# A change to a kernel

A Trainium2 kernel in Tile. Each change is traced through the code before it is run; then its result is given, and at the end why.

## The kernel

This version passes the check below.

~~~python
import math
from itertools import chain
import concourse.bass as bass
import concourse.tile as tile
from concourse import mybir, bass_isa
from concourse.masks import make_identity
F32 = mybir.dt.float32
F16 = mybir.dt.float16
BF16 = mybir.dt.bfloat16
I32 = mybir.dt.int32
AF = mybir.ActivationFunctionType
ALU = mybir.AluOpType
AX = mybir.AxisListType
PSUM = bass.MemoryType.PSUM
P = 128
D = 256
S = 1024
NT = S // P
H = 16
HD = 64
NPAIR = H // 2
E = 8
HID = 128
MH = 512
EPS = 1e-5
CX = 4.0
CQK = 8.0
AQK = CX * CQK
CV = 8.0
AV = CX * CV
CWO = 32.0
CW1 = 32.0
CG = 16.0
CW2 = 32.0
SEXP = 1.0 / (16.0 * AQK * AQK)
CM = 1024.0
LOGP = math.log(1024.0)
FILL = 0.85
JOBS = (0.75,)
GP = 4
BLD = 2
BU = 2
BH = 1
BAT = 3
PR = (0, 0, 0)
XP = 1
AP_ = 1
BWO = 1
PLO = 8
HACT = (0, 0, 1)
NPT = 3
BPT = 2
BPK = 4
LT = 1
LV = 5
class Job:
    def __init__(self, prep, comp):
        self.prep, self.comp, self.done = prep, comp, False
class Kernel:
    def __init__(self, tc, a, nb):
        self.tc, self.nc, self.a, self.nb = tc, tc.nc, a, nb
        self.n = 0
        self.fill, self.owed = [], 0.0
        self.jobs, self.job, self.job_owed = [], None, 0.0
    def tile(self, pool, shape, dt, tag, **kw):
        self.n += 1
        return pool.tile(shape, dt, tag=tag, name=f"{tag}_{self.n}", **kw)
    def S_(self):
        return self.tile(self.psS, [P, 1024], F32, "S")
    def C_(self):
        return self.tile(self.psC, [P, 512], F32, "C")
    def F_(self):
        return self.tile(self.psF, [P, 512], F32, "F")
    def run(self):
        tc = self.tc
        with tc.tile_pool(name="const", bufs=1) as self.cp, \
             tc.tile_pool(name="main", bufs=1) as self.mp, \
             tc.tile_pool(name="dram", bufs=1, space=bass.MemoryType.DRAM) as self.dp, \
             tc.tile_pool(name="psS", bufs=2, space=PSUM) as self.psS, \
             tc.tile_pool(name="psA", bufs=1, space=PSUM) as self.psA, \
             tc.tile_pool(name="psF", bufs=2, space=PSUM) as self.psF, \
             tc.tile_pool(name="psC", bufs=1, space=PSUM) as self.psC:
            self.x1d = [self.tile(self.dp, [S, D], F32, f"x1d{b}") for b in range(self.nb)]
            self.gd = self.tile(self.dp, [2 * self.nb, E, S], F32, "gd")
            self.av = self.psA.tile([P, 4, P], F32, tag="av", name="av")
            self.xa, self.h, self.ln1, self.late = {}, {}, {}, []
            with tc.tile_pool(name="setup", bufs=3) as self.sp:
                x0 = {i: self.load_x(0, i) for i in range(2)}
                self.setup_ffn()
                first, rest = self.front(0, x0), self.setup_attention()
                self.jobs += first
                while not first[-1].done:
                    self.job_step()
                self.finish(rest)
                self.add_bo()
            with tc.tile_pool(name="att", bufs=1) as self.ap:
                self.attention()
                self.drain()
                self.finish_jobs(self.jobs[:])
    def push(self, rank, g):
        at = len(self.fill)
        while at and self.fill[at - 1][0] > rank:
            at -= 1
        self.fill.insert(at, (rank, g))
        return g
    def pump(self, budget, job_budget):
        self.owed += budget
        while self.owed > 0 and self.fill:
            self.step()
        self.owed = min(self.owed, 1.0)
        self.job_owed += job_budget
        while self.job_owed > 0 and (self.job or self.jobs):
            self.job_step()
        self.job_owed = min(self.job_owed, 1.0)
    def step(self):
        item = self.fill[0]
        c = next(item[1], None)
        if c is None:
            self.fill.remove(item)
        else:
            self.owed -= c
    def job_step(self):
        if self.job is None:
            self.job = self.jobs.pop(0)
            for _ in self.job.prep:
                pass
        c = next(self.job.comp, None)
        if c is None:
            self.job.done, self.job = True, None
        else:
            self.job_owed -= c
            if self.jobs:
                next(self.jobs[0].prep, None)
    def drain(self, g=None):
        while self.fill and (g is None or any(x[1] is g for x in self.fill)):
            self.step()
    def finish_jobs(self, jobs):
        while not all(j.done for j in jobs):
            self.job_step()
    def finish(self, g):
        for _ in g:
            pass
    def split_w(self, src, scale, col, name, width):
        nc = self.nc
        C = src.shape[1]
        if name is None:
            hi = self.tile(self.sp, [P, C, width], F16, "sph", bufs=2)
            lo = self.tile(self.sp, [P, C, width], F16, "spl", bufs=2)
        else:
            hi = self.cp.tile([P, C, width], F16, tag=name + "h", name=name + "h")
            lo = self.cp.tile([P, C, width], F16, tag=name + "l", name=name + "l")
        def go():
            for c in range(C):
                if col is not None:
                    nc.vector.tensor_scalar(src[:, c, :], src[:, c, :], col[:, c:c + 1], scale, ALU.mult, ALU.mult)
                    nc.scalar.copy(hi[:, c, :], src[:, c, :])
                    nc.vector.tensor_tensor(lo[:, c, :], src[:, c, :], hi[:, c, :], ALU.subtract)
                else:
                    nc.scalar.mul(hi[:, c, :], src[:, c, :], scale)
                    nc.vector.scalar_tensor_tensor(lo[:, c, :], src[:, c, :], scale, hi[:, c, :],
                                                   ALU.mult, ALU.subtract)
                yield 0
        return hi, lo, go()
    def split_to(self, src, scale, col, dram, at):
        C, width = src.shape[1:]
        hi, lo, g = self.split_w(src, scale, col, None, width)
        yield from g
        for i, t in enumerate((hi, lo)):
            self.nc.sync.dma_start(dram[i, :, at:at + C * width].rearrange("p (c n) -> p c n", c=C), t[:])
    def split_now(self, *args):
        hi, lo, g = self.split_w(*args)
        for _ in g:
            pass
        return hi, lo
    def cols(self, ap, n, name):
        t = self.cp.tile([P, n], F32, tag=name, name=name)
        self.nc.sync.dma_start(t[:], ap.rearrange("(c p) -> p c", p=P), allow_slow_non_contiguous=True)
        return t
    def load_w(self, ap, c, width):
        t = self.tile(self.sp, [P, c, width], F32, "wload")
        self.nc.sync.dma_start(t[:], ap.rearrange("(c p) n -> p c n", p=P))
        return t
    def bias_cols(self, w, bcol, scale, base, name):
        nc = self.nc
        n = base.shape[1]
        out = self.cp.tile([P, n], F32, tag=name, name=name)
        ps = self.av[:, 0, :]
        for i in range(n):
            for kc in range(2):
                nc.tensor.matmul(ps[:, i:i + 1], w[:, kc, i * P:(i + 1) * P], bcol[:, kc:kc + 1],
                                 start=(kc == 0), stop=(kc == 1))
        nc.vector.tensor_tensor(out[:], ps[:, :n], base[:], ALU.add)
        nc.vector.tensor_scalar(out[:], out[:], scale, None, ALU.mult)
        return out
    def row_bcast(self, ap, n, name):
        t = self.cp.tile([P, n], F32, tag=name, name=name)
        self.nc.sync.dma_start(t[:], ap.rearrange("(o n) -> o n", o=1).broadcast_to([P, n]))
        return t
    def setup_ffn(self):
        nc, a, cp = self.nc, self.a, self.cp
        self.ident = cp.tile([P, P], F32, tag="ident", name="ident")
        make_identity(nc, self.ident[:])
        gw = self.tile(self.sp, [P, 2, E], F32, "gwl", bufs=1)
        nc.sync.dma_start(gw[:], a["gW"].rearrange("(c p) n -> p c n", p=P))
        self.rs = self.row_bcast(a["rs"], 1, "rs")
        wf = self.tile(self.sp, [P, E + 1, 512], F32, "wf", bufs=1)
        for kc in range(2):
            nc.sync.dma_start(wf[:, :E, kc * HID:(kc + 1) * HID],
                              a["W1f"][:, kc * P:(kc + 1) * P, :].rearrange("e p h -> p e h"))
            nc.sync.dma_start(wf[:, E, kc * HID:(kc + 1) * HID], a["Ws1"][kc * P:(kc + 1) * P, :])
        self.b1 = cp.tile([P, E + 1], F32, tag="b1f", name="b1f")
        nc.sync.dma_start(self.b1[:, :E], a["b1f"].rearrange("e p -> p e"), allow_slow_non_contiguous=True)
        nc.sync.dma_start(self.b1[:, E:], a["bs1"].rearrange("(p o) -> p o", o=1), allow_slow_non_contiguous=True)
        nc.sync.dma_start(wf[:, :E, 2 * HID:], a["W2f"].rearrange("e p n -> p e n"))
        nc.sync.dma_start(wf[:, E, 2 * HID:], a["Ws2"])
        b2 = self.tile(self.sp, [E + 1, 1, D], F32, "b2f", bufs=1)
        nc.sync.dma_start(b2[:E, 0, :], a["b2f"])
        nc.sync.dma_start(b2[E:E + 1, 0, :], a["bs2"].rearrange("(o n) -> o n", o=1))
        self.gw = self.split_now(gw, CW1, None, "gw", E)
        self.wfs = cp.tile([P, E + 1, 2, 512], F16, tag="wfs", name="wfs")
        for e in range(E + 1):
            nc.scalar.mul(self.wfs[:, e, 0, :], wf[:, e, :], CW1)
            nc.vector.scalar_tensor_tensor(self.wfs[:, e, 1, :], wf[:, e, :], CW1, self.wfs[:, e, 0, :],
                                           ALU.mult, ALU.subtract)
        self.b2h = cp.tile([E + 1, D], F16, tag="b2h", name="b2h")
        self.b2l = cp.tile([E + 1, D], F16, tag="b2l", name="b2l")
        nc.scalar.mul(self.b2h[:], b2[:, 0, :], CW2)
        nc.vector.scalar_tensor_tensor(self.b2l[:], b2[:, 0, :], CW2, self.b2h[:], ALU.mult, ALU.subtract)
        self.rank = cp.tile([P, NT, E], F32, tag="rank", name="rank")
        nc.gpsimd.iota(self.rank[:], [[0, NT], [-1, E]], base=E, channel_multiplier=0,
                       allow_small_or_imprecise_dtypes=True)
        self.gth = cp.tile([E + 1, S], F16, tag="gth", name="gth")
        self.gtl = cp.tile([E + 1, S], F16, tag="gtl", name="gtl")
        nc.gpsimd.memset(self.gth[:], CG)
        nc.gpsimd.memset(self.gtl[:], 0.0)
    def setup_attention(self):
        nc, a, cp = self.nc, self.a, self.cp
        self.mk = cp.tile([1, 2, P], F16, tag="mk", name="mk")
        nc.gpsimd.memset(self.mk[:], 0.0)
        nc.gpsimd.memset(self.mk[:, 0, P - 1:P], -999.0)
        nc.gpsimd.memset(self.mk[:, 1, 0:1], 1.0 / SEXP)
        self.V = []
        for i in range(2):
            t = cp.tile([P, NT, 2, 129], F16, tag=f"V{i}", name=f"V{i}")
            nc.gpsimd.memset(t[:, :, :, 64:65], 1.0)
            self.V.append(t)
        yield 0
        self.wqd = self.tile(self.dp, [NPAIR, P, 3, 2, 2, P], F16, "wqd")
        self.bqkv = []
        for i, n in enumerate("qkv"):
            s = self.cols(a[f"ln{n}_s"], 2, f"ln{n}s")
            bc = self.cols(a[f"ln{n}_b"], 2, f"ln{n}b")
            base = self.cols(a[f"b{n}"], NPAIR, f"b{n}base")
            w = self.load_w(a[f"W{n}"], 2, H * HD)
            bias = self.bias_cols(w, bc, AQK if i < 2 else AV, base, f"bias{n}")
            yield 0
            hi, lo, g = self.split_w(w, CQK if i < 2 else CV, s, None, H * HD)
            yield from g
            for l, t in enumerate((hi, lo)):
                for kc in range(2):
                    nc.sync.dma_start(self.wqd[:, :, i, l, kc].rearrange("c p n -> p c n"),
                                      t[:, kc].rearrange("p (c n) -> p c n", c=NPAIR))
            self.bqkv.append(bias)
        self.wod = self.tile(self.dp, [2, P, 8 * D], F16, "wod")
        w = self.load_w(a["Wo"], 8, D)
        self.bo = self.row_bcast(a["bo"], D, "bo")
        bv = self.tile(self.sp, [P, NPAIR, P], F32, "bvb", bufs=1)
        nc.vector.tensor_copy(bv[:], self.bqkv[2][:].unsqueeze(2).to_broadcast([P, NPAIR, P]))
        ps = self.av[:, 2:4, :].rearrange("p a b -> p (a b)")
        for c in range(NPAIR):
            nc.tensor.matmul(ps, bv[:, c, :], w[:, c, :], start=(c == 0), stop=(c == NPAIR - 1))
        nc.vector.scalar_tensor_tensor(self.bo[:], ps, 1.0 / AV, self.bo[:], ALU.mult, ALU.add)
        yield from self.split_to(w, CWO, None, self.wod, 0)
        s = self.cols(a["lnm_s"], 2, "lnms")
        bc = self.cols(a["lnm_b"], 2, "lnmb")
        base = self.cols(a["b1"], 4, "b1base")
        w = self.load_w(a["W1"], 2, MH)
        self.mb1 = self.bias_cols(w, bc, 1.0, base, "mb1")
        hi, lo, g = self.split_w(w, CW1, s, "mw1", MH)
        yield from g
        self.mw1 = hi, lo
        w = self.load_w(a["W2"], 4, D)
        hi, lo, g = self.split_w(w, CW2, None, "mw2", D)
        yield from g
        self.mw2 = hi, lo
        self.mb2 = self.row_bcast(a["b2"], D, "mb2")
    def stats(self, x, mv, r, twice=False):
        nc = self.nc
        for t in range(4):
            st = self.tile(self.mp, [P, 6], F32, "bst", bufs=2)
            nc.vector.bn_stats(st[:], x[:, t, :])
            nc.vector.bn_aggr(mv[:, t, :], st[:])
            if t % 2:
                yield 0
        k = 2 if twice else 1
        v = self.tile(self.mp, [P, 4, 2], F32, "var", bufs=2)[:, :, :k]
        nc.vector.tensor_scalar(v[:, :, 0], mv[:, :, 1], EPS, None, ALU.add)
        if twice:
            nc.vector.scalar_tensor_tensor(v[:, :, 1], v[:, :, 0], EPS, mv[:, :, 1], ALU.mult, ALU.add)
        o = r[:, :, :k]
        u = self.tile(self.mp, [P, 4, 2], F32, "rsq", bufs=2)[:, :, :k]
        nc.vector.tensor_scalar(o.bitcast(I32), v.bitcast(I32), 1, None, ALU.logical_shift_right)
        nc.vector.tensor_scalar(o.bitcast(I32), o.bitcast(I32), -1, 0x5f3759df, ALU.mult, ALU.add)
        for _ in range(3):
            nc.vector.tensor_tensor(u, o, o, ALU.mult)
            nc.vector.scalar_tensor_tensor(u, u, -0.5, v, ALU.mult, ALU.mult)
            nc.vector.scalar_tensor_tensor(o, u, 1.5, o, ALU.add, ALU.mult)
        nc.vector.tensor_scalar(o[:, :, k - 1], o[:, :, k - 1], CX, None, ALU.mult)
        yield 0
    def ln_tiles(self, name, bufs=2):
        return (self.tile(self.mp, [P, 4, 2], F32, name + "mv", bufs=bufs),
                self.tile(self.mp, [P, 4, 2], F32, name + "r", bufs=bufs))
    def transposed(self, x, mv, r, xt, dma):
        nc = self.nc
        for g in range(0, 4, 2):
            xn = self.tile(self.mp, [P, 2, D], F32, "ld", bufs=BLD)
            for t in range(2):
                i = g + t
                nc.vector.tensor_scalar(xn[:, t, :], x[:, i, :], mv[:, i, 0:1], r[:, i:i + 1],
                                        ALU.subtract, ALU.mult)
            if dma:
                st = self.tile(self.mp, [P, 2, 2, D], F16, "xs", bufs=2)
                nc.scalar.copy(st[:, :, 0], xn[:])
                (nc.gpsimd if XP else nc.vector).tensor_tensor(st[:, :, 1], xn[:], st[:, :, 0], ALU.subtract)
                nc.sync.dma_start_transpose(xt[:, g:g + 2].rearrange("p t i c -> p (t i) c"),
                                            st[:].rearrange("p t i c -> p (t i c)"))
            else:
                ps = self.F_()
                pv = ps[:].rearrange("p (t k c) -> p t k c", t=2, k=2)
                for t in range(2):
                    for kc in range(2):
                        nc.tensor.transpose(pv[:, t, kc, :], xn[:, t, kc * P:(kc + 1) * P], self.ident[:])
                nc.scalar.copy(xt[:, g:g + 2, 0:2, :], pv)
                nc.vector.tensor_tensor(xt[:, g:g + 2, 2:4, :], pv, xt[:, g:g + 2, 0:2, :], ALU.subtract)
            yield 0
    def half_tile(self):
        return self.tile(self.mp, [P, 4, 4, P], F16, "xF", bufs=2)
    def mm3(self, out, wh, wl, xh, xl, first=True, last=True):
        mm = self.nc.tensor.matmul
        mm(out, wh, xh, start=first, stop=False)
        mm(out, wh, xl, start=False, stop=False)
        mm(out, wl, xh, start=False, stop=last)
    def router(self, xt, slot, half):
        nc, wk = self.nc, self.mp
        gh, gl = self.gw
        n = 4
        ps = self.F_()
        for t in range(n):
            o = ps[:, t * E:(t + 1) * E]
            for kc in range(2):
                self.mm3(o, xt[:, t, kc, :], xt[:, t, 2 + kc, :], gh[:, kc, :], gl[:, kc, :],
                         first=(kc == 0), last=(kc == 1))
        def new(tag):
            return self.tile(wk, [P, n, E], F32, tag)[:]
        def new1(tag):
            return self.tile(wk, [P, n], F32, tag)[:]
        rank = self.rank[:, :n]
        sc = new("sc")
        nc.scalar.activation(sc, ps[:, :n * E].rearrange("p (t e) -> p t e", e=E), AF.Exp, scale=-1.0 / (CX * CW1))
        nc.vector.tensor_scalar(sc, sc, 1.0, None, ALU.add)
        nc.vector.reciprocal(sc, sc)
        nc.vector.tensor_scalar(sc, sc, self.rs[:], None, ALU.mult)
        yield 0
        tops, ones = [], []
        cur = sc
        for i in range(2):
            m = new1(f"top{i}")
            nc.vector.tensor_reduce(m, cur, AX.X, ALU.max)
            eq = new("eq")
            nc.vector.tensor_tensor(eq, cur, m.unsqueeze(2).to_broadcast([P, n, E]), ALU.is_equal)
            nc.vector.tensor_tensor(eq, eq, rank, ALU.mult)
            f = new1("first")
            nc.vector.tensor_reduce(f, eq, AX.X, ALU.max)
            oh = new(f"oh{i}")
            nc.vector.tensor_tensor(oh, rank, f.unsqueeze(2).to_broadcast([P, n, E]), ALU.is_equal)
            tops.append(m)
            ones.append(oh)
            if i == 0:
                nxt = new("sc2")
                nc.vector.scalar_tensor_tensor(nxt, oh, -1e30, sc, ALU.mult, ALU.add)
                cur = nxt
            yield 0
        den = new1("den")
        nc.vector.tensor_tensor(den, tops[0], tops[1], ALU.add)
        nc.vector.reciprocal(den, den)
        nc.vector.tensor_scalar(den, den, CG, None, ALU.mult)
        g = new("gates")
        for i in range(2):
            nc.vector.tensor_tensor(tops[i], tops[i], den, ALU.mult)
            nc.vector.tensor_tensor(ones[i], ones[i], tops[i].unsqueeze(2).to_broadcast([P, n, E]), ALU.mult)
        nc.vector.tensor_tensor(g, ones[0], ones[1], ALU.add)
        yield 0
        gt = self.tile(wk, [E, 512], F32, "ld", bufs=BLD)
        ps = self.F_()
        for t in range(4):
            nc.tensor.transpose(ps[:E, t * P:(t + 1) * P], g[:, t, :], self.ident[:])
        o = slice(half * 512, half * 512 + 512)
        nc.scalar.copy(gt[:], ps[:E, :])
        nc.sync.dma_start(self.gd[slot, :, o], gt[:])
        nc.scalar.copy(self.gth[:E, o], gt[:])
        nc.vector.tensor_tensor(self.gtl[:E, o], gt[:], self.gth[:E, o], ALU.subtract)
        yield 0
    def ffn(self, x, slot, half, burst, before=None, after=None):
        nc, wk = self.nc, self.mp
        mm = nc.tensor.matmul
        xt = None
        def prep():
            nonlocal xt
            mv, r = self.ln_tiles("f")
            yield from self.stats(x(), mv, r)
            xt = self.half_tile()
            yield from self.transposed(x(), mv, r[:, :, 0], xt, not burst)
            yield from self.router(xt, slot, half)
        def first(q, out):
            qs = slice(half * 512 + q * 256, half * 512 + q * 256 + 256)
            u = self.tile(wk, [P, E + 1, 256], F32, "u", bufs=BU)
            ts = slice(q * 2, q * 2 + 2)
            for es in ((0, 1, 2, 3), (4, 5, 6, 7), (8,)) if burst else ((0, 1), (2, 3), (4, 5), (6, 7), (8,)):
                ps = self.S_() if burst else self.F_()
                for i, e in enumerate(es):
                    o = ps[:, i * 256:i * 256 + 256]
                    for kc in range(2):
                        ks = slice(kc * HID, (kc + 1) * HID)
                        self.mm3(o.rearrange("p (t c) -> p t c", t=2), self.wfs[:, e, 0, ks], self.wfs[:, e, 1, ks],
                                 xt[:, ts, kc, :], xt[:, ts, 2 + kc, :], first=(kc == 0), last=(kc == 1))
                    nc.scalar.activation(u[:, e, :], o, AF.Gelu if burst else AF.Identity, bias=self.b1[:, e:e + 1],
                                         scale=1.0 / (CX * CW1))
                yield 0.65 * len(es)
            if not burst:
                nc.scalar.activation(u[:], u[:], AF.Gelu)
            hp = self.tile(wk, [P, 2, E + 1, 256], F16, "hp", bufs=BH)
            for g in range(4):
                es = slice(g * 2, g * 2 + 2)
                gb = self.tile(wk, [P, 2, 256], F32, "gb", bufs=2)
                nc.sync.dma_start(gb[:], self.gd[slot, es, qs].unsqueeze(0).broadcast_to([P, 2, 256]))
                (nc.gpsimd if g < GP else nc.vector).tensor_tensor(u[:, es], u[:, es], gb[:], ALU.mult)
                nc.scalar.copy(hp[:, 0, es], u[:, es])
                nc.vector.tensor_tensor(hp[:, 1, es], u[:, es], hp[:, 0, es], ALU.subtract)
                yield 0
            nc.scalar.mul(hp[:, 0, E], u[:, E], CG)
            nc.vector.scalar_tensor_tensor(hp[:, 1, E], u[:, E], CG, hp[:, 0, E], ALU.mult, ALU.subtract)
            out.append(hp)
            yield 0
        def second(q, hp):
            acc = self.C_()
            for e in range(E + 1):
                wh, wl = self.wfs[:, e, 0, 256:], self.wfs[:, e, 1, 256:]
                for t in range(2):
                    ts = slice(t * P, (t + 1) * P)
                    o = acc[:, t * D:(t + 1) * D]
                    mm(o, hp[:, 0, e, ts], wh, start=(e == 0 and t == 0), stop=False, skip_group_check=True)
                    mm(o, hp[:, 0, e, ts], wl, start=False, stop=False, skip_group_check=True)
                    mm(o, hp[:, 1, e, ts], wh, start=False, stop=False, skip_group_check=True)
                    if e == E:
                        tg = slice(half * 512 + q * 256 + t * P, half * 512 + q * 256 + (t + 1) * P)
                        mm(o, self.gth[:, tg], self.b2h[:], start=False, stop=False, skip_group_check=True)
                        mm(o, self.gth[:, tg], self.b2l[:], start=False, stop=False, skip_group_check=True)
                        mm(o, self.gtl[:, tg], self.b2h[:], start=False, stop=True, skip_group_check=True)
                yield 0.65
            xs = x()[:, q * 2:q * 2 + 2, :].rearrange("p t d -> p (t d)")
            nc.vector.scalar_tensor_tensor(xs, acc[:], 0.5 / (CG * CW2), xs, ALU.mult, ALU.add)
        def comp():
            hid = []
            yield from first(0, hid)
            yield from first(1, hid)
            yield from second(0, hid[0])
            yield from second(1, hid[1])
            yield from after()
        return Job(prep(), comp())
    def half_of(self, a, half):
        return a[half * 512:half * 512 + 512].rearrange("(t p) d -> p t d", p=P)
    def load_x(self, b, half):
        x = self.tile(self.mp, [P, 4, D], F32, "x", bufs=2)
        self.nc.sync.dma_start(x[:], self.half_of(self.a["x"][b], half))
        return x
    def front(self, b, xs=None):
        nc = self.nc
        self.ln1[b] = []
        xs = xs or {}
        def job(half):
            def x():
                if half not in xs:
                    xs[half] = self.load_x(b, half)
                return xs[half]
            def after():
                nc.sync.dma_start(self.half_of(self.x1d[b], half), x()[:])
                ln = self.ln_tiles("a", 6)
                self.ln1[b].append(ln)
                yield from self.stats(x(), *ln, True)
                if b == 0:
                    yield from self.front_ln(b, half, x())
            return self.ffn(x, 2 * b, half, b == 0, after=after)
        return [job(0), job(1)]
    def front_ln(self, b, half, x=None):
        nc, mp = self.nc, self.mp
        if half == 0:
            self.h[b] = self.tile(mp, [P, NT, D], F32, "h", bufs=2)
            self.xa[b] = self.tile(mp, [P, NT, 4, P], F16, "xA")
        hs = slice(half * 4, half * 4 + 4)
        h, xa = self.h[b][:, hs], self.xa[b][:, hs]
        if x is None:
            x = h
            nc.sync.dma_start(h, self.half_of(self.x1d[b], half))
        mv, r = self.ln1[b][half]
        yield from self.transposed(x, mv, r[:, :, 1], xa, b > 0)
        for t in range(4):
            nc.vector.tensor_scalar(h[:, t, :], x[:, t, :], mv[:, t, 0:1], r[:, t, 0:1], ALU.subtract, ALU.mult)
        self.late.append(h)
        if b:
            self.add_bo()
        yield 0
    def add_bo(self):
        for h in self.late:
            self.nc.gpsimd.tensor_tensor(h, h, self.bo[:].unsqueeze(1).to_broadcast([P, 4, D]), ALU.add)
        self.late = []
    def project_qk(self, b, p):
        nc = self.nc
        xa = self.xa[b]
        w = self.tile(self.mp, [P, 3, 2, 2, P], F16, "wq", bufs=2)
        nc.sync.dma_start(w[:], self.wqd[p])
        self.wq[b, p] = w
        st = self.staged[b, p] = []
        for i in range(2):
            wh, wl, bias = w[:, i, 0], w[:, i, 1], self.bqkv[i]
            hi = self.tile(self.ap, [P, S], F16, "qk"[i] + "hi", bufs=2 - i)
            lo = self.tile(self.ap, [P, S], F16, "qk"[i] + "lo", bufs=1 + i)
            for g in range(2):
                o = slice(g * 512, g * 512 + 512)
                ps = self.F_()
                for kc in range(2):
                    self.mm3(ps[:].rearrange("p (t c) -> p t c", t=4), wh[:, kc], wl[:, kc],
                             xa[:, g * 4:g * 4 + 4, kc, :], xa[:, g * 4:g * 4 + 4, 2 + kc, :],
                             first=(kc == 0), last=(kc == 1))
                nc.scalar.activation(hi[:, o], ps[:], AF.Identity, bias=bias[:, p:p + 1], scale=1.0)
                nc.vector.scalar_tensor_tensor(lo[:, o], ps[:], bias[:, p:p + 1], hi[:, o], ALU.add, ALU.subtract)
                yield 1.3
            st += [hi, lo]
    def stack(self, b, p, j):
        dma = self.nc.sync.dma_start
        qh, ql, kh, kl = self.staged[b, p]
        r = slice(j * 64, j * 64 + 64)
        A = self.tile(self.ap, [P, S], F16, "A", bufs=2)
        C = self.tile(self.ap, [P, S], F16, "C", bufs=2)
        dma(A[0:64, :], qh[r, :])
        dma(A[64:128, :], ql[r, :])
        dma(C[0:64, :], kh[r, :])
        dma(C[64:128, :], kh[r, :])
        self.stacks[b, p, j] = A, C, qh[r, :], kl[r, :]
    def project_v(self, b, p):
        nc = self.nc
        xa = self.xa[b]
        V = self.V[(b * NPAIR + p) % 2]
        w = self.wq.pop((b, p))
        wh, wl = w[:, 2, 0], w[:, 2, 1]
        for g in range(2):
            ps = self.F_()
            for t in range(4):
                for kc in range(2):
                    self.mm3(ps[:, t * P:(t + 1) * P], xa[:, g * 4 + t, kc, :], xa[:, g * 4 + t, 2 + kc, :], wh[:, kc], wl[:, kc],
                             first=(kc == 0), last=(kc == 1))
            src = ps[:].rearrange("p (t j d) -> p t j d", t=4, j=2)
            vs = V[:, g * 4:g * 4 + 4]
            nc.scalar.copy(vs[:, :, :, 0:64], src)
            nc.vector.tensor_tensor(vs[:, :, :, 65:129], src, vs[:, :, :, 0:64], ALU.subtract)
            yield 1.4
    def att_transposed(self, b, p, att):
        nc = self.nc
        st = self.tile(self.ap, [P, 2, S], F16, "pk", bufs=BPK)
        av = att[:].rearrange("p t d -> p (t d)")
        nc.scalar.copy(st[:, 0], av)
        (nc.gpsimd if AP_ else nc.vector).tensor_tensor(st[:, 1], av, st[:, 0], ALU.subtract)
        aT = self.tile(self.ap, [P, 2, S], F16, "aT", bufs=BAT)
        nc.sync.dma_start_transpose(aT[:].rearrange("p i (t c) -> p (i t) c", c=P), st[:].rearrange("p i k -> p (i k)"))
        self.aT[b, p] = aT[:, 0], aT[:, 1]
        yield 0.3
    def scores(self, i):
        nc, ap = self.nc, self.ap
        mm = nc.tensor.matmul
        b, p, j, t = self.chunks[i]
        A, C, qh, kl = self.stacks[b, p, j]
        qs = slice(t * P, (t + 1) * P)
        ps = self.S_()
        for h in range(2):
            mm(ps[:, h * 512:h * 512 + 512], A[:, qs], C[:, h * 512:h * 512 + 512], start=True, stop=False,
               skip_group_check=True)
        if t == 0:
            mm(ps[:, S - P:], self.mk[:, 1, :], self.mk[:, 0, :], start=False, stop=False, skip_group_check=True)
        for h in range(2):
            mm(ps[:, h * 512:h * 512 + 512], qh[:, qs], kl[:, h * 512:h * 512 + 512], start=False, stop=True,
               skip_group_check=True)
        mx = self.tile(ap, [P, 2], F32, "mx", bufs=4)
        nc.vector.tensor_reduce(mx[:, 0:1], ps[:], AX.X, ALU.max)
        nc.scalar.activation(mx[:, 1:2], mx[:, 0:1], AF.Copy, scale=-SEXP, bias=LOGP)
        pt = self.tile(ap, [P, S], F32, "pt", bufs=BPT)
        nc.scalar.activation(pt[:], ps[:], AF.Exp, bias=mx[:, 1:2], scale=SEXP)
        self.live[i] = pt
    def turned(self, i):
        nc = self.nc
        pt = self.live[i]
        pk = self.tile(self.ap, [P, 2, S], F16, "pk", bufs=BPK)
        if HACT[i % len(HACT)]:
            nc.scalar.copy(pk[:, 0], pt[:])
        else:
            nc.vector.tensor_copy(pk[:, 0], pt[:])
        s = PLO * P
        if PLO:
            nc.gpsimd.tensor_tensor(pk[:, 1, :s], pt[:, :s], pk[:, 0, :s], ALU.subtract)
        if PLO < NT:
            nc.vector.tensor_tensor(pk[:, 1, s:], pt[:, s:], pk[:, 0, s:], ALU.subtract)
        pT = self.tile(self.ap, [P, 2 * NT, P], F16, "pT", bufs=NPT)
        nc.sync.dma_start_transpose(pT[:], pk[:].rearrange("p i k -> p (i k)"))
        self.live[i] = pT
    def values(self, i):
        nc, ap = self.nc, self.ap
        mm = nc.tensor.matmul
        b, p, j, t = self.chunks[i]
        pT = self.live.pop(i)
        V = self.V[(b * NPAIR + p) % 2]
        o = self.av[:, t % 4, :]
        for k in range(NT):
            vhi = V[:, k, j, 0:65]
            mm(o[:, 0:65], pT[:, k, :], vhi, start=(k == 0), stop=False, skip_group_check=True)
            mm(o[:, 0:64], pT[:, k, :], V[:, k, j, 65:129], start=False, stop=False, skip_group_check=True)
            mm(o[:, 0:65], pT[:, NT + k, :], vhi, start=False, stop=(k == NT - 1), skip_group_check=True)
        if t == 0 and j == 0:
            self.att[b, p] = self.tile(ap, [P, NT, P], F32, "at")
        if t % 2:
            w = self.av[:, t % 4 - 1:t % 4 + 1, :]
            rc = self.tile(ap, [P, 2], F32, "rc", bufs=2)
            nc.vector.reciprocal(rc[:], w[:, :, 64])
            nc.vector.tensor_tensor(self.att[b, p][:, t - 1:t + 1, j * 64:j * 64 + 64], w[:, :, 0:64],
                                    rc[:].unsqueeze(2).to_broadcast([P, 2, 64]), ALU.mult)
    def attention(self):
        self.staged, self.stacks, self.aT, self.live, self.att, self.wq = {}, {}, {}, {}, {}, {}
        self.chunks = [(b, p, j, t) for b in range(self.nb) for p in range(NPAIR) for j in range(2)
                       for t in range(NT)]
        N = len(self.chunks)
        self.finish(self.project_qk(0, 0))
        self.finish(self.project_v(0, 0))
        self.stack(0, 0, 0)
        fronts, backs = {}, {}
        for k in range(1, min(3, self.nb)):
            fronts[k] = self.front(k)
            self.jobs += fronts[k]
        for i in range(N + LV):
            if i < N:
                b, p, j, t = self.chunks[i]
                nxt = (b, p + 1) if p + 1 < NPAIR else (b + 1, 0)
                more = nxt[0] < self.nb
                if j == 0 and t == 0:
                    if p + 1 == NPAIR and more:
                        self.finish_jobs(fronts[b + 1])
                        if b - 1 in backs:
                            self.finish_jobs(backs[b - 1])
                        self.push(1, self.front_ln(b + 1, 0))
                        self.push(1, self.front_ln(b + 1, 1))
                    if more:
                        qk = self.push(1, self.project_qk(*nxt))
                if j == 0 and t == 1:
                    self.stack(b, p, 1)
                if j == 0 and t == 6 and more:
                    pv = self.push(3, self.project_v(*nxt))
                if j == 1 and t == 2 and more:
                    self.drain(qk)
                    self.stack(*nxt, 0)
                if j == 1 and t == NT - 1 and more:
                    self.drain(pv)
            if 0 <= i - LT < N:
                with self.tc.high_priority(offset=PR[0]):
                    self.turned(i - LT)
            if i < N:
                with self.tc.high_priority(offset=PR[1]):
                    self.scores(i)
            self.pump(FILL, JOBS[b % len(JOBS)])
            if 0 <= i - LV < N:
                b, p, j, t = self.chunks[i - LV]
                with self.tc.high_priority(offset=PR[2]):
                    self.values(i - LV)
                if t == NT - 1 and j == 1:
                    self.push(2, self.att_transposed(b, p, self.att.pop((b, p))))
                    if p % 2:
                        self.push(2, self.outproj(b, p - 1))
                    if p == NPAIR - 1:
                        backs[b] = self.back(b)
                        self.push(2, self.queue(backs[b]))
                        if b + 3 < self.nb:
                            fronts[b + 3] = self.front(b + 3)
                            self.push(2, self.queue(fronts[b + 3]))
    def outproj(self, b, p):
        nc, mp = self.nc, self.mp
        h = self.h[b]
        w = self.tile(mp, [P, 2, 2, D], F16, "wo", bufs=BWO)
        nc.sync.dma_start(w[:], self.wod[:, :, p * D:p * D + 2 * D].rearrange("i p (c n) -> p i c n", c=2))
        aT = [self.aT.pop((b, p + c)) for c in range(2)]
        for g in range(4):
            ps = self.F_()
            for t in range(2):
                ts = slice((g * 2 + t) * P, (g * 2 + t + 1) * P)
                for c in range(2):
                    self.mm3(ps[:, t * D:(t + 1) * D], aT[c][0][:, ts], aT[c][1][:, ts], w[:, 0, c], w[:, 1, c],
                             first=(c == 0), last=(c == 1))
                yield 0.65
            hv = h[:, g * 2:g * 2 + 2, :].rearrange("p t d -> p (t d)")
            nc.vector.scalar_tensor_tensor(hv, ps[:], 1.0 / (AV * CWO), hv, ALU.mult, ALU.add)
    def queue(self, jobs):
        self.jobs += jobs
        yield 0
    def back(self, b):
        nc, mp = self.nc, self.mp
        h = self.h[b]
        burst = b == self.nb - 1
        def half_h(half):
            return lambda: h[:, half * 4:half * 4 + 4]
        def after(half):
            nc.sync.dma_start(self.half_of(self.a["out"][b], half), half_h(half)())
            yield 0
        return ([self.mlp(b, half, half_h(half)(), burst) for half in range(2)] +
                [self.ffn(half_h(half), 2 * b + 1, half, burst, after=lambda half=half: after(half))
                 for half in range(2)])
    def mlp(self, b, half, h, burst):
        nc, mp = self.nc, self.mp
        w1h, w1l = self.mw1
        w2h, w2l = self.mw2
        xt = None
        def prep():
            nonlocal xt
            mv, r = self.ln_tiles("f")
            yield from self.stats(h, mv, r)
            xt = self.half_tile()
            yield from self.transposed(h, mv, r[:, :, 0], xt, not burst)
            for g in range(0, 4, 2):
                y = self.tile(mp, [P, 2, D], F32, "ld", bufs=BLD)
                nc.sync.dma_start(y[:], self.half_of(self.x1d[b], half)[:, g:g + 2])
                hv = h[:, g:g + 2, :]
                nc.gpsimd.tensor_tensor(hv, hv, y[:], ALU.add)
                nc.gpsimd.tensor_tensor(hv, hv, self.mb2[:].unsqueeze(1).to_broadcast([P, 2, D]), ALU.add)
                yield 0
        def first(q, out):
            ts = slice(q * 2, q * 2 + 2)
            u = self.tile(mp, [P, E + 1, 256], F32, "u", bufs=BU)
            for g in range(2):
                ps = self.F_()
                for i in range(2):
                    c = g * 2 + i
                    cs = slice(c * P, (c + 1) * P)
                    o = ps[:, i * 256:i * 256 + 256]
                    for kc in range(2):
                        self.mm3(o.rearrange("p (t c) -> p t c", t=2), w1h[:, kc, cs], w1l[:, kc, cs],
                                 xt[:, ts, kc, :], xt[:, ts, 2 + kc, :], first=(kc == 0), last=(kc == 1))
                    nc.scalar.activation(u[:, c, :], o, AF.Gelu_apprx_tanh if burst else AF.Identity,
                                         bias=self.mb1[:, c:c + 1], scale=1.0 / (CX * CW1))
                yield 1.3
            if not burst:
                nc.scalar.activation(u[:, :4], u[:, :4], AF.Gelu_apprx_tanh)
            hp = self.tile(mp, [P, 2, E + 1, 256], F16, "hp", bufs=BH)
            nc.scalar.mul(hp[:, 0, :4], u[:, :4], CG)
            nc.vector.scalar_tensor_tensor(hp[:, 1, :4], u[:, :4], CG, hp[:, 0, :4], ALU.mult, ALU.subtract)
            out.append(hp)
            yield 0
        def second(q, hp):
            acc = self.C_()
            for t in range(2):
                ts = slice(t * P, (t + 1) * P)
                for c in range(4):
                    self.mm3(acc[:, t * D:(t + 1) * D], hp[:, 0, c, ts], hp[:, 1, c, ts], w2h[:, c, :], w2l[:, c, :],
                             first=(c == 0), last=(c == 3))
                yield 1.3
            hv = h[:, q * 2:q * 2 + 2, :].rearrange("p t d -> p (t d)")
            nc.vector.scalar_tensor_tensor(hv, acc[:], 1.0 / (CG * CW2), hv, ALU.mult, ALU.add)
        def comp():
            hid = []
            yield from first(0, hid)
            yield from first(1, hid)
            yield from second(0, hid[0])
            yield from second(1, hid[1])
        return Job(prep(), comp())
_MAP = {"x": "L0_attn_x", "gW": "L0_ffn_gate_W", "W1f": "L0_ffn_W1", "b1f": "L0_ffn_b1", "W2f": "L0_ffn_W2",
        "b2f": "L0_ffn_b2", "Ws1": "L0_ffn_Ws1", "bs1": "L0_ffn_bs1", "Ws2": "L0_ffn_Ws2", "bs2": "L0_ffn_bs2",
        "rs": "L0_ffn_route_scale"}
for _n in ("lnq_s", "lnq_b", "Wq", "bq", "lnk_s", "lnk_b", "Wk", "bk", "lnv_s", "lnv_b", "Wv", "bv", "Wo", "bo",
           "lnm_s", "lnm_b", "W1", "b1", "W2", "b2"):
    _MAP[_n] = "L0_attn_" + _n
def kernel(**inputs):
    import numpy as _np
    import concourse.bacc as _bacc
    from concourse.bass_utils import run_bass_kernel_spmd as _run
    nc = _bacc.Bacc("TRN2", target_bir_lowering=False, num_devices=1)
    arrays, aps = {}, {}
    for short, name in _MAP.items():
        v = _np.ascontiguousarray(inputs[name])
        if v.ndim == 0:
            v = v.reshape(1)
        arrays[f"in_{name}_dram"] = v
        aps[short] = nc.dram_tensor(f"in_{name}_dram", v.shape, mybir.dt.from_np(v.dtype), kind="ExternalInput").ap()
    shape = arrays["in_L0_attn_x_dram"].shape
    aps["out"] = nc.dram_tensor("out_0_dram", shape, F32, kind="ExternalOutput").ap()
    with tile.TileContext(nc, schedule_with_timeline_sim=True) as tc:
        Kernel(tc, aps, shape[0]).run()
    r = _run(nc, [arrays], core_ids=[0])
    return r.results[0]["out_0_dram"]
~~~

## The check

Each version is built for the chip and then run in the instruction-level simulator with its race detector on. The run must end, and the outputs must be finite and agree with the reference within bounds. A version can fail by a data race, a semaphore race, a deadlock, NaN or inf, wrong values, a read of memory that it has not written, or a refusal by the build. The simulator fills memory that was never written with NaN and refuses most reads of bytes that still belong to an earlier tile. Tile gives a tile its slot at its first write; tiles of one tag take their slots in the order in which the code first writes them, while other ready work may be reordered; a deadlock over slots is found when the kernel is built.

## Change 1, to the kernel above

~~~diff
--- before.py
+++ after.py
@@ -35,6 +35,7 @@
 SEXP = 1.0 / (16.0 * AQK * AQK)
 CM = 1024.0
 LOGP = math.log(1024.0)
+EV = 0
 FILL = 0.85
 JOBS = (0.75,)
 GP = 4
@@ -54,14 +55,15 @@
 LT = 1
 LV = 5
 class Job:
-    def __init__(self, prep, comp):
-        self.prep, self.comp, self.done = prep, comp, False
+    def __init__(self, quarters, prep, first, second, after=None, dep=None):
+        self.quarters, self.prep, self.first, self.second = quarters, prep, first, second
+        self.after, self.dep, self.done = after, dep, False
 class Kernel:
     def __init__(self, tc, a, nb):
         self.tc, self.nc, self.a, self.nb = tc, tc.nc, a, nb
         self.n = 0
         self.fill, self.owed = [], 0.0
-        self.jobs, self.job, self.job_owed = [], None, 0.0
+        self.jobs, self.job_owed, self.runner, self.idle = [], 0.0, self.run_jobs(), True
     def tile(self, pool, shape, dt, tag, **kw):
         self.n += 1
         return pool.tile(shape, dt, tag=tag, name=f"{tag}_{self.n}", **kw)
@@ -89,14 +91,14 @@
                 self.setup_ffn()
                 first, rest = self.front(0, x0), self.setup_attention()
                 self.jobs += first
-                while not first[-1].done:
-                    self.job_step()
+                self.finish_jobs(first)
                 self.finish(rest)
                 self.add_bo()
             with tc.tile_pool(name="att", bufs=1) as self.ap:
                 self.attention()
                 self.drain()
                 self.finish_jobs(self.jobs[:])
+                self.finish_jobs(self.last)
     def push(self, rank, g):
         at = len(self.fill)
         while at and self.fill[at - 1][0] > rank:
@@ -109,7 +111,7 @@
             self.step()
         self.owed = min(self.owed, 1.0)
         self.job_owed += job_budget
-        while self.job_owed > 0 and (self.job or self.jobs):
+        while self.job_owed > 0 and not (self.idle and not self.jobs):
             self.job_step()
         self.job_owed = min(self.job_owed, 1.0)
     def step(self):
@@ -120,17 +122,41 @@
         else:
             self.owed -= c
     def job_step(self):
-        if self.job is None:
-            self.job = self.jobs.pop(0)
-            for _ in self.job.prep:
+        self.job_owed -= next(self.runner)
+    def run_jobs(self):
+        pend = []
+        def prep_next():
+            if self.jobs and (self.jobs[0].dep is None or self.jobs[0].dep.done):
+                next(self.jobs[0].prep, None)
+        def flush():
+            while pend:
+                job, q, g = pend.pop()
+                for c in g:
+                    prep_next()
+                    yield c
+                if q == job.quarters[-1]:
+                    for c in job.after() if job.after else ():
+                        yield c
+                    job.done = True
+        while True:
+            if not self.jobs:
+                yield from flush()
+                self.idle = True
+                while not self.jobs:
+                    yield 0
+            self.idle = False
+            job = self.jobs.pop(0)
+            if job.dep and not job.dep.done:
+                yield from flush()
+            for _ in job.prep:
                 pass
-        c = next(self.job.comp, None)
-        if c is None:
-            self.job.done, self.job = True, None
-        else:
-            self.job_owed -= c
-            if self.jobs:
-                next(self.jobs[0].prep, None)
+            for q in job.quarters:
+                out = []
+                for c in job.first(q, out):
+                    prep_next()
+                    yield c
+                yield from flush()
+                pend.append((job, q, job.second(q, out[0])))
     def drain(self, g=None):
         while self.fill and (g is None or any(x[1] is g for x in self.fill)):
             self.step()
@@ -400,7 +426,7 @@
         nc.scalar.copy(self.gth[:E, o], gt[:])
         nc.vector.tensor_tensor(self.gtl[:E, o], gt[:], self.gth[:E, o], ALU.subtract)
         yield 0
-    def ffn(self, x, slot, half, burst, before=None, after=None):
+    def ffn(self, x, slot, half, burst, after, dep=None):
         nc, wk = self.nc, self.mp
         mm = nc.tensor.matmul
         xt = None
@@ -423,8 +449,12 @@
                         ks = slice(kc * HID, (kc + 1) * HID)
                         self.mm3(o.rearrange("p (t c) -> p t c", t=2), self.wfs[:, e, 0, ks], self.wfs[:, e, 1, ks],
                                  xt[:, ts, kc, :], xt[:, ts, 2 + kc, :], first=(kc == 0), last=(kc == 1))
-                    nc.scalar.activation(u[:, e, :], o, AF.Gelu if burst else AF.Identity, bias=self.b1[:, e:e + 1],
-                                         scale=1.0 / (CX * CW1))
+                    if burst or e >= EV:
+                        nc.scalar.activation(u[:, e, :], o, AF.Gelu if burst else AF.Identity,
+                                             bias=self.b1[:, e:e + 1], scale=1.0 / (CX * CW1))
+                    else:
+                        nc.vector.tensor_scalar(u[:, e, :], o, 1.0 / (CX * CW1), self.b1[:, e:e + 1],
+                                                ALU.mult, ALU.add)
                 yield 0.65 * len(es)
             if not burst:
                 nc.scalar.activation(u[:], u[:], AF.Gelu)
@@ -459,14 +489,7 @@
                 yield 0.65
             xs = x()[:, q * 2:q * 2 + 2, :].rearrange("p t d -> p (t d)")
             nc.vector.scalar_tensor_tensor(xs, acc[:], 0.5 / (CG * CW2), xs, ALU.mult, ALU.add)
-        def comp():
-            hid = []
-            yield from first(0, hid)
-            yield from first(1, hid)
-            yield from second(0, hid[0])
-            yield from second(1, hid[1])
-            yield from after()
-        return Job(prep(), comp())
+        return Job(range(2), prep(), first, second, after, dep)
     def half_of(self, a, half):
         return a[half * 512:half * 512 + 512].rearrange("(t p) d -> p t d", p=P)
     def load_x(self, b, half):
@@ -714,9 +737,10 @@
         def after(half):
             nc.sync.dma_start(self.half_of(self.a["out"][b], half), half_h(half)())
             yield 0
-        return ([self.mlp(b, half, half_h(half)(), burst) for half in range(2)] +
-                [self.ffn(half_h(half), 2 * b + 1, half, burst, after=lambda half=half: after(half))
-                 for half in range(2)])
+        m = [self.mlp(b, half, half_h(half)(), burst) for half in range(2)]
+        self.last = [self.ffn(half_h(half), 2 * b + 1, half, burst, lambda half=half: after(half), m[half])
+                     for half in range(2)]
+        return m + self.last
     def mlp(self, b, half, h, burst):
         nc, mp = self.nc, self.mp
         w1h, w1l = self.mw1
@@ -767,13 +791,7 @@
                 yield 1.3
             hv = h[:, q * 2:q * 2 + 2, :].rearrange("p t d -> p (t d)")
             nc.vector.scalar_tensor_tensor(hv, acc[:], 1.0 / (CG * CW2), hv, ALU.mult, ALU.add)
-        def comp():
-            hid = []
-            yield from first(0, hid)
-            yield from first(1, hid)
-            yield from second(0, hid[0])
-            yield from second(1, hid[1])
-        return Job(prep(), comp())
+        return Job(range(2), prep(), first, second)
 _MAP = {"x": "L0_attn_x", "gW": "L0_ffn_gate_W", "W1f": "L0_ffn_W1", "b1f": "L0_ffn_b1", "W2f": "L0_ffn_W2",
         "b2f": "L0_ffn_b2", "Ws1": "L0_ffn_Ws1", "bs1": "L0_ffn_bs1", "Ws2": "L0_ffn_Ws2", "bs2": "L0_ffn_bs2",
         "rs": "L0_ffn_route_scale"}
~~~

### Trace

1. The diff, hunk by hunk.
- `EV = 0`: a new constant.
- `Job` now holds quarters, `prep`, `first`, `second`, `after`, `dep`.
- `Kernel.__init__`: one generator `runner = self.run_jobs()` and an `idle` flag replace `self.job`.
- `run`: `finish_jobs(first)` replaces the while loop, and `finish_jobs(self.last)` is added at the end.
- `pump`: new loop condition.
- `job_step`/`run_jobs`: the `second` of each quarter is held in `pend` and emitted after the next `first`. This shifts accesses to tags `hp` (1 slot), `C` (1), `x` (2), `bst`/`var`/`rsq` (2 each), `u` (2), `xF` (2), and to `gth`/`gtl`.
- `ffn`: new signature, a vector branch for `e < EV`, and `comp` removed.
- `back`: FFN jobs get `dep=m[half]`, and `self.last` is set.
- `mlp`: `comp` removed.

2. The EV branch. With `EV = 0`, `e >= EV` is always true, so the vector instruction is never emitted. The activation is the old one. Closed.

3. Runner control. `finish_jobs(first)` steps until both front(0) jobs are done. Order emitted: j0.prep, j0.first(0), j0.first(1), j0.second(0), j1.prep, j1.first(0), j0.second(1), j0.after, j1.first(1), j1.second(0). The queue is then empty, so `yield from flush()` emits j1.second(1) and j1.after. `done` is set on `q == job.quarters[-1]`, and `range(2)[-1]` is 1. `self.idle` starts True, but `finish_jobs` calls `job_step` regardless. In `pump`, an idle runner with an empty queue stops the loop. No endless Python loop here.

4. `hp` with one slot. Does first(1) writing hp1 before second(0) reads hp0 in code order lock up? hp1 waits for the release of hp0, which needs only the matmuls of second(0). Those need hp0, `wfs`, `gth`/`gtl`, `b2h`/`b2l` and the `C` slot, none of which needs hp1. The same holds for B.first(0) against A.second(1): A.second(1) reads A's hp1 and takes `C` after A.second(0), which is already emitted. Closed.

5. Dependencies in `back`. Queue: M0, M1, F0 (dep M0), F1 (dep M1). M0.second(1) is flushed after M1.first(0), so M0 is done before F0 is popped. `prep_next` tests `self.jobs[0].dep.done`, so F0 reads h half 0 only afterwards. M1.second(1) is flushed after F0.first(0), and F1's prep is held until then. Closed.

6. Preparation two jobs ahead. In attention, `for k in range(1, min(3, self.nb))` queues front(1) and front(2) when the batch has at least 3 elements. Call the jobs A=(1,half 0), B=(1,half 1), C=(2,half 0). After A.first(1), A.second(0) is flushed and A.second(1) is put in `pend`. B is popped and its prep ends. In `for c in job.first(q, out): prep_next()` for B's quarter 0, `self.jobs[0]` is now C with `dep` None. C.prep therefore starts while A.second(1) and A.after are still unemitted. In the old code A's `comp` had run to its end before this point.

7. Does C's early start fit the `x` tag? `load_x` uses `bufs=2`. The front(0) tiles are finished, so A's and B's tiles hold both slots. The first call of C.prep evaluates `self.stats(x(), mv, r)`, which emits the load of C's x. That write must wait for the release of A's x. The last accesses to A's x are in A.second(1) (`scalar_tensor_tensor(xs, acc[:], ... xs ...)`) and A.after: the DMA to `x1d` and `yield from self.stats(x(), *ln, True)`. All are emitted later in code. By itself that is a legal forward wait, as in step 4.

8. Does any access in A.after need something held behind C? `stats` takes `st = self.tile(self.mp, [P, 6], F32, "bst", bufs=2)` and writes it with `bn_stats(st[:], x[:, t, :])`. C.prep calls 1 and 2 emit C's four bst tiles during B.first(0). A.after's four bst tiles come in the flush after B.first(0). Tiles of one tag are first written in code order, so A.after's first bst waits behind all four of C's.

9. The circle closes:
- C's first bst is written from C's x, so it needs C's load.
- C's load needs the slot of A's x.
- A's x is released only after A.after's `bn_stats` has read it.
- A.after's `bn_stats` must first-write a bst tile, which has to follow C's bst tiles.

Could B's x slot serve instead? B's x is read in B.second(0), B.second(1) and B.after, and B.after's bst tiles are later still in the same tag. The tag order on `x` offers only those two slots. `var` and `rsq` repeat the same ordering. No engine reordering can break a cycle made of slot order and data.

10. Is the batch large enough? The diff leaves `nb = shape[0]` from the inputs, whose number is not printed. The code has `min(3, self.nb)` and `if b + 3 < self.nb: fronts[b + 3] = self.front(b + 3)`, written for at least 4. With nb of 2, no third front job would stand behind B, and this cycle would be absent.

11. The gate tiles. `gth`/`gtl` are single tiles. Yields of C.prep: stats 3, transposed 2, router 5. The `gth[:E, o]` write sits between yields 9 and 10. B.first(0), not burst, yields 5 + 4 + 1 = 10 times, so the tenth `prep_next` emits C's router write to columns 0..511. A.second(1) is flushed after it and reads `self.gth[:, tg]` at columns 256..511. It would multiply b2 by another batch's gates: an ordered but wrong value wherever C is an FFN of the same half as A. For F0, F1 of back(0) followed by front(3), the pattern recurs without the x cycle. This fault would show only if the build finished.

12. Other tags. `xF` has 2 slots: C's xt waits for A's xt, whose readers A.first(0) and A.first(1) are already emitted. The `gd` slots `2 * b` differ between A and C, and A's gb reads are already emitted. The final `finish_jobs(self.jobs[:])` flushes the last second and output DMA. These close.

13. Weighing. The cycle over `x` and `bst` is certain on every schedule once three fronts exist, and it is met when slots are assigned in the build. The stale gates of step 11 come only in execution. Forecast: a deadlock found at the build, the main doubt being the unprinted batch size.

Verdict before the run: it deadlocks (chance of passing: 4 in 100).

### Result

The version deadlocked.

~~~text
DeadlockException: Deadlock detected!
Tile x_827_5984 (needed by I-5985, InstDMACopy from kernel.py::497) is waiting for a slot of tag 'x' of pool 'main' (bufs=2); all of that tag's slots are held by x_581_4327, x_612_4459.
Tile wo_1268_9133 (needed by I-9134, InstDMACopy from kernel.py::716) is waiting for a slot of tag 'wo' of pool 'main' (bufs=1); all of that tag's slots are held by wo_970_7000.
Tile wq_1227_8876 (needed by I-8877, InstDMACopy from kernel.py::543) is waiting for a slot of tag 'wq' of pool 'main' (bufs=2); all of that tag's slots are held by wq_1121_8112, wq_929_6701.
Tile hp_892_6468 (needed by I-6549, InstActivation from kernel.py::470) is waiting for a slot of tag 'hp' of pool 'main' (bufs=1); all of that tag's slots are held by hp_760_5503.
Tile gb_1041_7557 (needed by I-7558, InstDMACopy from kernel.py::465) is waiting for a slot of tag 'gb' of pool 'main' (bufs=2); all of that tag's slots are held by gb_1039_7547, gb_1040_7552.
If the tiles on a line above must be live at the same time, raise bufs= for their tag or give some of them another tag.
  line 815, in kernel: with tile.TileContext(nc, schedule_with_timeline_sim=True) as tc:
~~~

## Trying a fix

Step 9 found this: x_827 waits on both `x` slots, held by x_581 and x_612. The other lines are likely downstream. A repair must withhold preparation while a last quarter is pending, including during its flush; this gate also cures step 11's gate overwrite, which extra `bst` slots would leave.

~~~diff
--- before.py
+++ after.py
@@ -127,9 +127,11 @@
         pend = []
         def prep_next():
+            if any(q == job.quarters[-1] for job, q, _ in pend):
+                return
             if self.jobs and (self.jobs[0].dep is None or self.jobs[0].dep.done):
                 next(self.jobs[0].prep, None)
         def flush():
             while pend:
-                job, q, g = pend.pop()
+                job, q, g = pend[-1]
                 for c in g:
                     prep_next()
@@ -139,4 +141,5 @@
                         yield c
                     job.done = True
+                pend.pop()
         while True:
             if not self.jobs:
~~~

C's preparation now starts only in B's `first(1)`, after A's `second(1)` and `after` have been emitted, so the load of C's `x` waits on nothing behind C's `bst` tiles, and C's router overwrites only gates already read. Slot counts do not change. Keeping the entry in `pend` until its flush ends is safe, since flushes do not nest. A hidden ordering fault over `hp`, `u` or the PSUM tiles remains the main risk. Chance of passing: 87 in 100.

The patched version passed the check.

The run confirms that holding `prep_next()` back removes the deadlock and leaves right values; it was not run on a chip. The patch cures the fault and gives up early preparation while another job's last quarter is pending. "A repair must withhold preparation while a last quarter is pending" is too wide: when F0 is popped, `for _ in job.prep` still finishes F0's preparation while M1's last quarter is pending, which is safe, since M1 reads no gates and F0's preparation loads no `x` tile. For a job queued during a flush that began on an empty queue, the gate may withhold more than needed.

## Why change 1 failed

The deciding rules are the check's statement of first-write order per tag and the code's `bufs=2` for `x`. The message confirms the full tag but names no closing edge.

The gate tiles close a second circle. C's router, emitted at the tenth call, writes `self.gth[:E, o]`. A.second(1), emitted later, reads those columns, so it waits for C while still holding A's x and hp, and C in turn waits for A's x slot. The `bst` circle alone would leave A.second(1) free to release hp, but the message shows hp_760, the last `hp` tile made before x_827 and so A's, still held. So a reader emitted after an overwrite of its bytes waits for the writer, and that wait can close a slot cycle before any wrong value is computed.

The old `comp` protected the passing kernel: A finished before C's prep began.

On a chip. The build stops while the instructions are being ordered, so no program exists and nothing reaches a chip.

On a chip. The build stops while the instructions are being ordered, so no program exists and nothing reaches a chip.

The trace in hindsight. The forecast before the first run was right. Steps 6 to 9 decided it, with a real circle through `x` and `bst`.

Step 4 is false in "The same holds for B.first(0) against A.second(1)": A.second(1) needs `gth` columns that C's router, emitted first, writes, so it waits on C's x. Step 11 is false in "This fault would show only if the build finished", and step 13 in "The stale gates of step 11 come only in execution": that read-after-write edge closes its own circle in the build.

Step 3 is false where it lists j1.prep after j0.second(0): `prep_next()` emits j1's ten pieces during j0.first(0), which yields eight times in burst form, and the first two yields of j0.first(1). No third front job stands in the queue then, so the slip does no harm. Step 6 places the end of B's preparation too late in the same way: its ten pieces are emitted during A.first(0), so nothing is left of it when B is popped.

The counts of ten yields in prep and ten in B.first(0) recount correctly. A third `x` tile asked for at this point, while two later than those of front(0) hold the slots, settles step 10's doubt: the batch has at least three elements. The patched version holds C's router back until A.second(1) has been emitted, so the second fault is absent from it too.

To carry over. When a change defers one job's tail in a software pipeline, list every tile and shared buffer the tail still reads, and check the preparation that is now emitted before that tail. It must not rewrite what the tail still reads, and where it waits for a slot that the tail holds, nothing in the tail may wait for it, by data or by the order of first writes in a tag. A rewrite emitted before a deferred reader also makes that reader wait, so it can close a slot cycle as well as give wrong values.
